# A change to a kernel

A Trainium2 kernel in raw Bass. Each change is traced through the code before it is run; then its result is given, and at the end why.

## The inputs

From the reference program:

~~~python
kernel_name = 'mk_audio_tower_d1_tok_audfeat256_r4_673788'
~~~

The reference program's inputs, by name, type and shape:

~~~text
x: float32 [64, 256, 64]
L0_tok_W_qry: float32 [64, 64]
L0_tok_W_key: float32 [64, 64]
L0_tok_v: float32 [64]
L0_tok_b: float32 [64]
L0_attn_WQ: float32 [64, 512]
L0_attn_WK: float32 [64, 512]
L0_attn_WV: float32 [64, 512]
L0_attn_Wout: float32 [512, 64]
L0_attn_bout: float32 [64]
L0_ffn_Wg: float32 [8, 64]
L0_ffn_bg: float32 [8]
L0_ffn_W1: float32 [8, 256, 64]
L0_ffn_b1: float32 [8, 256]
L0_ffn_W2: float32 [8, 64, 256]
L0_ffn_b2: float32 [8, 64]
~~~

## The kernel

This version passes the check below. Parts that the changes do not touch are left out, as marked.

~~~python
import concourse.bass as bass
import concourse.mybir as mybir
import numpy as np
from contextlib import ExitStack
F32 = mybir.dt.float32
F32R = mybir.dt.float32r
BF16 = mybir.dt.bfloat16
I32 = mybir.dt.int32
ALU = mybir.AluOpType
ACT = mybir.ActivationFunctionType
AX = mybir.AxisListType
BATCH, LENGTH, C = 64, 256, 64
WIN = 9
TOKENS = LENGTH - WIN + 1
HALF = TOKENS // 2
PAIR = 2 * TOKENS
HEADS, HP = 8, 4
EXPERTS, HID = 8, 256
# ... lines 19 to 21 left out
PADDED = 4 * QUARTER
EPS = 1e-5
ATTN_SCALE = float(np.float32(1.0) / np.sqrt(np.float32(8.0)).astype(np.float32))
RSQRT_GUESS = 0x5F3759DF
GLANCE, WINDOW, GRAM, PEAK, ATTEND = "glance", "window", "gram", "peak", "attend"
SETTLE, MIX = "settle", "mix"
LAG = {GLANCE: 0, WINDOW: 1, GRAM: 1, PEAK: 2, ATTEND: 2, SETTLE: 3, MIX: 4}
# ... lines 29 to 31 left out
BIG_ORDER = [("l1_0", MIX), ("l1_1", MIX), ("l1_2", MIX), ("l1_3", MIX), ("l1_4", MIX), ("rb0", SETTLE),
             ("rb1", SETTLE), ("l1_5", MIX), ("s0", ATTEND), ("s1", ATTEND), ("s2", ATTEND), ("s3", ATTEND),
             ("l1_6", MIX), ("s4", ATTEND), ("s5", ATTEND), ("l1_7", MIX), ("g0", GRAM), ("g1", GRAM),
             ("mx0", GRAM), ("s6", ATTEND), ("mx1", GRAM), ("yn0", MIX), ("yn1", MIX), ("s7", ATTEND),
             ("mx2", GRAM), ("mx3", GRAM), ("g2", GRAM), ("g3", GRAM), ("mx4", GRAM), ("mx5", GRAM),
             ("mx6", GRAM), ("mx7", GRAM)]
SUM_ORDER = [("l2_0", MIX), ("l2_1", MIX), ("av0", ATTEND), ("av1", ATTEND), ("l2_2", MIX), ("l2_3", MIX),
# ... lines 39 to 45 stand in the diff
                      ("pick", 16),
                      ("vplace", WIN * 32)):
    CONSTS[_name] = (_at, _at + _width)
    _at += _width
CONST_COLS = _at
CONST_KEPT = CONSTS["vplace"][0]
class Turn:
# ... lines 53 to 56 left out
    def value(self, per, plus):
        if self.j is None:
            return per * self.c + plus
        return self.j * (2 * per) + (per * self.c + plus)
    def pair(self, stage):
        return Turn(self.c - LAG[stage], self.j)
# ... lines 63 to 71 left out
class Ring:
    def __init__(self, nc, ctx, name, order, slots, banks):
        self.order, self.slots, self.banks = order, slots, banks
        self.filled = [ctx.enter_context(nc.semaphore(f"{name}_filled{n}")) for n in range(slots)]
        self.drained = [ctx.enter_context(nc.semaphore(f"{name}_drained{n}")) for n in range(slots)]
    def use(self, step, turn):
        names = [s for s, _ in self.order]
        if turn.j is None:
            n = sum(Turn(c).active(stage) for c in range(turn.c) for _, stage in self.order)
            n += sum(turn.active(stage) for _, stage in self.order[:names.index(step)])
            return n % self.slots, n // self.slots
        start = sum(Turn(c).active(stage) for c in range(STEADY) for _, stage in self.order)
        n = start + len(names) * (turn.c - STEADY) + names.index(step)
        return n % self.slots, turn.j * (2 * len(names) // self.slots) + n // self.slots
def hold(eng, sem, value):
    if not isinstance(value, int) or value > 0:
        eng.wait_ge(sem, value)
def hi_half(ap):
    return ap.bitcast(BF16).rearrange("p (n two) -> p n two", two=2)[:, :, 1]
def audio_tower(nc, io):
    ctx = ExitStack()
    with ctx:
        def sb(name, shape, dt=F32):
            return ctx.enter_context(nc.sbuf_tensor(name, shape, dt))
        def sem(name):
            return ctx.enter_context(nc.semaphore(name))
# ... lines 98 to 100 left out
        tok_v = sb("tok_v", [128, 1])
        tok_b = sb("tok_b", [128, 1])
        vplace = sb("vplace", [128, WIN, 32])
        a_hi = sb("a_hi", [128, HEADS, 2, C], F32R)
# ... lines 105 to 116 stand in the diff
        xt = sb("xt", [128, 264])
        kq = sb("kq", [128, 2, 264])
        tanh = sb("tanh", [128, WIN, PADDED])
        sc = sb("sc", [128, 128])
# ... lines 121 to 124 left out
        sn = sb("sn", [128, 4, 32])
        wt = sb("wt", [128, PADDED])
# ... lines 127 to 130 left out
        sqr = sb("sqr", [HALF, 4, C])
        nn = sb("nn", [HALF, 2, 4, C])
        nhl = sb("nhl", [HALF, 4, 2 * C], F32R)
        nst = sb("nst", [128, 2, PAIR], F32R)
        g_hi = sb("g_hi", [128, 2, HEADS, PAIR], F32R)
        g_lo = sb("g_lo", [128, 2, HEADS, PAIR], F32R)
# ... lines 137 to 141 left out
        rden = sb("rden", [128, TOKENS])
        pick = sb("pick", [128, 8, 128], BF16)
        room = sb("room", [128, 4, 8, C])
        room_flat = room[:, :, :, :].rearrange("p q e c -> p (q e c)")
        utn = room_flat[:, 0:2 * HP * TOKENS].rearrange("p (b h s) -> p b h s", b=2, h=HP)
# ... lines 147 to 156 stand in the diff
        beats = sb("beats", [HALF, 4, EXPERTS, EXPERTS])
        duel = sb("duel", [HALF, 4, EXPERTS, EXPERTS])
        rank = sb("rank", [HALF, 4, EXPERTS])
        comb = sb("comb", [HALF, 2, 4, EXPERTS])
        hid = sb("hid", [128, 4, 2, PAIR])
        yt = sb("yt", [128, EP, PAIR])
        res = sb("res", [HALF, 2, 4, C])
        psum = ctx.enter_context(nc.psum_tensor("psum", [128, 8, 512], F32))
        big = Ring(nc, ctx, "big", BIG_ORDER, 2, 2)
        sums = Ring(nc, ctx, "sums", SUM_ORDER, 2, 1)
        tok = Ring(nc, ctx, "tok", TOK_ORDER, 1, 1)
        mid = Ring(nc, ctx, "mid", MID_ORDER, 1, 1)
        def big_ps(slot):
            return psum[:, 2 * slot:2 * slot + 2, :]
        def sum_ps(slot):
            return psum[:, 4 + slot, :]
        tok_ps, mid_ps = psum[:, 6, :], psum[:, 7, :]
        def cst(name, rows=128):
            a, b = CONSTS[name]
            return const[0:rows, a:b]
        ident = cst("ident")
        wq_in = prob[0:64, 0, 0:512]
        wk_in = prob[0:64, 1, 0:512]
        wv_in = prob[0:64, 2, 0:512]
        wo_in = prob[:, 3, 0:HP * C].rearrange("p (h c) -> p h c", h=HP)
# ... lines 182 to 189 stand in the diff
        w_mapped = sem("w_mapped")
        x_loaded = [sem("x_loaded0"), sem("x_loaded1")]
        t_summed = sem("t_summed")
        tanh_done = sem("tanh_done")
        s_shifted = sem("s_shifted")
        s_exped = sem("s_exped")
        w_split = sem("w_split")
        s_normed = sem("s_normed")
        n_split = sem("n_split")
        den_loaded = [sem("den_loaded0"), sem("den_loaded1")]
        ut_done = sem("ut_done")
        den_inverted = sem("den_inverted")
        first_loaded = sem("first_loaded")
# ... lines 203 to 209 stand in the diff
        y_summed = sem("y_summed")
        out_ready = sem("out_ready")
        out_stored = [sem("out_stored0"), sem("out_stored1")]
        dve_step = sem("dve_step")
# ... lines 214 to 220 stand in the diff
                set_up()
            for c in range(1, LOOP_FROM):
                run(Turn(c))
            with eng.Fori(LOOP_FROM // 2, LOOP_TO // 2) as j:
# ... lines 225 to 229 left out
        def _(sp):
            sp.dma_start(const[:, :], io["const"][:, 0:CONST_KEPT]).then_inc(first_loaded, 16)
            sp.wait_ge(zeroed, 1)
            for w, name in ((key_w, "W_key"), (qry_w, "W_qry")):
                for b in range(2):
                    sp.dma_start(w[64 * b:64 * b + 64, 64 * b:64 * b + 64], io[name]).then_inc(first_loaded, 16)
            def set_up():
                loads = [(tok_b[0:64, :], io["b"]), (tok_b[64:128, :], io["b"]),
                         (wq_in, io["WQ"]), (wk_in, io["WK"]), (wv_in, io["WV"]),
# ... lines 239 to 249 stand in the diff
                assert len(loads) == N_LOADS
            def dram(view, turn):
                if turn.j is None:
                    return view[turn.c // 2:turn.c // 2 + 1, turn.buf]
                return view[bass.ds(turn.j + turn.c // 2, 1), turn.buf]
            def run(turn):
                if turn.active(GLANCE):
                    p = turn.pair(GLANCE)
                    if turn.j is not None or p.c >= 2:
# ... lines 259 to 263 left out
                if turn.active(PEAK):
                    p = turn.pair(PEAK)
                    slot, n = tok.use("mt", turn)
                    sp.wait_ge(tok.drained[slot], n + 1)
                    sp.dma_start(g_hi[63:64, p.buf, :, :].bitcast(F32).rearrange("o h (b s) -> o (h b) s", b=2),
                                 mneg[:, :].bitcast(F32)).then_inc(m_stored[p.buf], 16)
                if turn.active(ATTEND):
                    p = turn.pair(ATTEND)
                    sp.wait_ge(ut_done, p.value(1, 1))
# ... lines 273 to 277 left out
                if turn.active(MIX):
                    p = turn.pair(MIX)
                    sp.wait_ge(out_ready, p.value(1, 1))
# ... lines 281 to 288 left out
        def _(pool):
            def expert_sum(turn):
                p = turn.pair(MIX)
                for half in range(2):
                    slot, n = big.use(f"yn{half}", turn)
                    pool.wait_ge(big.drained[slot], n + 1)
                    q = yw[:, 2 * half:2 * half + 2]
                    step = p.value(8, 4 * half)
                    for i, width in enumerate((4, 2, 1)):
                        nc.gpsimd.tensor_tensor(q[:, :, 0:width, :], q[:, :, 0:width, :],
                                                q[:, :, width:2 * width, :], ALU.add).then_inc(y_summed, 1)
# ... lines 300 to 302 left out
                    last = nc.gpsimd.tensor_tensor(res[:, p.buf, 2 * half:2 * half + 2, :], q[:, :, 0, :],
# ... lines 304 to 306 left out
                    else:
                        last.then_inc(out_ready, 1)
                        pool.wait_ge(out_ready, p.value(1, 1))
                        pool.sem_inc(y_summed, 1)
            def query_plus_key(turn):
                p = turn.pair(GLANCE)
                slot, n = tok.use("kq", turn)
                pool.wait_ge(tok.drained[slot], n + 1)
                if turn.active(WINDOW):
                    pool.wait_ge(tok.filled[0], tok.use("sc", turn)[1] + 1)
                rows = PADDED // WIN
                q = kq[:, 1, 0:PADDED].rearrange("p (a e) -> p a e", e=WIN)
                k = kq[:, 0, 0:PADDED + WIN].rearrange("p (a e) -> p a e", e=WIN)
                for r in range(WIN):
                    t = tanh[:, r, :].rearrange("p (a e) -> p a e", e=WIN)
                    last = nc.gpsimd.tensor_tensor(t[:, :, 0:r + 1], q[:, :, 0:r + 1],
# ... lines 323 to 336 left out
        def _(act):
            act.wait_ge(loaded, 16 * N_LOADS)
            def relu(turn, e):
# ... lines 340 to 342 left out
                        s, m = sums.use(f"l2_{(e - 4) // 2}", turn)
                        act.wait_ge(sums.filled[s], m + 1)
                elif e % 2 == 0 and turn.pair(MIX).active(GLANCE) and (turn.j is not None or turn.pair(MIX).c >= 1):
# ... lines 346 to 355 stand in the diff
                    s, m = big.use("yn1", turn.ago(1))
                    act.wait_ge(big.filled[s], m + 1)
                act.wait_ge(sums.filled[slot], n + 1)
                nc.scalar.activation(yt[:, ep, :], sum_ps(slot)[:, 0:PAIR], ACT.Identity,
                                     bias=b2[:, ep:ep + 1]).then_inc(sums.drained[slot], 1)
            def scores_exp(turn, i):
                p = turn.pair(ATTEND)
                slot, n = big.use(f"s{i}", turn)
                if i % 2 == 0 and (i >= 4 or turn.j is not None or p.c >= 1):
# ... lines 365 to 367 left out
                nc.scalar.activation(prob[0:HALF, i % 4, :].rearrange("p (k n) -> p k n", k=2),
                                     big_ps(slot)[0:HALF, :, 0:PAIR], ACT.Exp).then_inc(big.drained[slot], 1)
            def attn_sums(turn, i):
                slot, n = sums.use(f"av{i}", turn)
                if i % 2 == 0 and turn.active(SETTLE):
                    s, m = big.use(f"rb{i // 2}", turn)
                    act.wait_ge(big.drained[s], m + 1)
# ... lines 375 to 377 left out
                nc.scalar.activation(ut[:, i // 2, 2 * (i % 2):2 * (i % 2) + 2, :],
                                     sum_ps(slot)[:, 0:PAIR].rearrange("p (k n) -> p k n", k=2), ACT.Copy
                                     ).then_inc(sums.drained[slot], 1)
                if i == HP - 1:
                    s, m = sums.use("av2", turn)
                    act.wait_ge(sums.drained[s], m + 1)
                    act.wait_ge(sums.drained[slot], n + 1)
                    act.sem_inc(ut_done, 1)
            def window_exp(turn):
                act.wait_ge(s_shifted, turn.pair(WINDOW).value(1, 1))
                nc.scalar.activation(sexp[:, :, :], sexp[:, :, :], ACT.Exp).then_inc(s_exped, 1)
            def residual(turn):
# ... lines 390 to 392 left out
                act.wait_ge(mid.filled[slot], n + 1)
                nc.scalar.activation(h2[:, p.buf, :, :].rearrange("p q c -> p (q c)"),
                                     mid_ps[0:HALF, 0:4 * C], ACT.Copy).then_inc(mid.drained[slot], 1)
            def norm1_cols(turn):
                p = turn.pair(WINDOW)
                if turn.j is not None or p.c >= 2:
# ... lines 399 to 402 left out
                nc.scalar.activation(nst[:, p.buf, :], tok_ps[:, 0:PAIR], ACT.Copy).then_inc(tok.drained[slot], 1)
            def norm2_cols(turn):
                p = turn.pair(SETTLE)
                slot, n = mid.use("n2st", turn)
                if turn.j is not None or p.c >= 2:
                    s, m = big.use("l1_7", turn.ago(1))
# ... lines 409 to 419 stand in the diff
            def gram_hi(turn, g):
                p = turn.pair(GRAM)
                slot, n = big.use(f"g{g}", turn)
                if g == 0 and (turn.j is not None or p.c >= 2):
# ... lines 424 to 426 left out
                nc.scalar.activation(g_hi[:, p.buf, 2 * g:2 * g + 2, :], big_ps(slot)[:, :, 0:PAIR], ACT.Copy
                                     ).then_inc(g_hi_done, 1)
            def window_tanh(turn):
                act.wait_ge(t_summed, turn.pair(GLANCE).value(1, 1))
                t = tanh[:, :, :].rearrange("p r w -> p (r w)")
                nc.scalar.activation(t, t, ACT.Tanh, bias=tok_b[:, :]).then_inc(tanh_done, 1)
            def maxima(turn):
# ... lines 434 to 438 left out
                nc.scalar.activation(mneg[:, :], tok_ps[0:16, 0:TOKENS], ACT.Copy, scale=-1.0
                                     ).then_inc(tok.drained[slot], 1)
            def run(turn):
                win, glance, gram, peak = (turn.active(s) for s in (WINDOW, GLANCE, GRAM, PEAK))
                attend, settle, mix = turn.active(ATTEND), turn.active(SETTLE), turn.active(MIX)
# ... lines 444 to 456 left out
                settle and residual(turn)
# ... lines 458 to 465 left out
                gram and gram_hi(turn, 0)
                mix and expert_out(turn, 2)
                gram and gram_hi(turn, 1)
# ... lines 469 to 475 stand in the diff
                glance and window_tanh(turn)
                attend and attn_sums(turn, 2)
                settle and gate_exp(turn)
# ... lines 479 to 481 left out
        def _(dve):
            count = {"base": 0, "n": 0}
            def link(ins):
                count["n"] += 1
                ins.then_inc(dve_step, 1)
                dve.wait_ge(dve_step, count["base"] + count["n"])
# ... lines 488 to 495 stand in the diff
            def set_up():
                dve.wait_ge(loaded, 16 * N_LOADS)
                of = cst("pick").rearrange("p (k par o) -> p k par o", par=2, o=1)
                V.tensor_copy(pick[:, :, :].rearrange("p k (par c) -> p k par c", par=2),
# ... lines 500 to 509 stand in the diff
                              ).then_inc(w_mapped, 1)
            def set_up_products():
                dve.wait_ge(w_mapped_pe, 2)
                for par in range(2):
                    last = V.tensor_scalar(a_all.rearrange("p (h k c) -> p h k c", h=HP, k=2)[:, :, par, :],
                                           psum[:, 2 + par, 0:HP * C].rearrange("p (h c) -> p h c", h=HP),
                                           ATTN_SCALE, None, ALU.mult)
                link(last)
                a_twice = a_all.rearrange("p (h o c) -> p h o c", o=1, c=C).broadcast_to([128, HEADS, 2, C])
                link(V.tensor_copy(a_hi[:, :, :, :], a_twice))
                V.tensor_tensor(a_lo[:, :, :, :], a_twice, a_hi[:, :, :, :], ALU.subtract).then_inc(w_mapped, 1)
                for par in range(2):
# ... lines 522 to 528 stand in the diff
                link(V.tensor_scalar(s[:, 1, :], s[:, 0, :], -1.0 / C, None, ALU.mult))
                ins = V.tensor_tensor(c, src, s[:, 1, :].rearrange("p (q o) -> p q o", o=1)
                                      .broadcast_to([HALF, 4, C]), ALU.add)
                if freed is None:
                    link(ins)
                else:
                    ins.then_inc(freed[0], 1)
                    dve.wait_ge(freed[0], freed[1])
                link(V.tensor_tensor(q, c, c, ALU.mult))
                link(V.tensor_reduce(s[:, 2, :], q, AX.X, ALU.add))
                link(V.tensor_scalar(s[:, 2, :], s[:, 2, :], 1.0 / C, EPS, ALU.mult, ALU.add))
                v, y, t = s[:, 2, :], s[:, 3, :], s[:, 4, :]
                link(V.tensor_single_scalar(y.bitcast(I32), v.bitcast(I32), 1, ALU.logical_shift_right))
                link(V.tensor_scalar(y.bitcast(I32), y.bitcast(I32), -1.0, float(RSQRT_GUESS), ALU.mult, ALU.add))
                for _ in range(3):
# ... lines 544 to 551 stand in the diff
                    ins = V.tensor_tensor(t[32 * n + 32:32 * n + 32 + rows, :], whole, hi_half(whole), ALU.subtract)
                    if n == 0:
                        link(ins)
                return ins
            def invert(turn):
                p = turn.pair(SETTLE)
                dve.wait_ge(den_loaded[p.buf], p.rounds(32, 32))
                if turn.j is not None or p.c >= 1:
                    s, m = big.use("rb1", turn.ago(1))
                    dve.wait_ge(big.filled[s], m + 1)
                link(V.reciprocal(rden[0:16, :], den[:, :]))
                pieces(rden, 16).then_inc(den_inverted, 1)
            def normalise(turn, b):
                if b == 0:
                    hold(dve, out_ready, turn.pair(MIX).value(1, 0))
                    if turn.j is not None or turn.pair(SETTLE).c >= 1:
                        dve.wait_ge(mid.filled[0], mid.use("op", turn.ago(1))[1] + 1)
                slot, n = big.use(f"rb{b}", turn)
                dve.wait_ge(big.filled[slot], n + 1)
                V.tensor_tensor(utn[:, b, :, :].rearrange("p (k r) s -> p k (r s)", k=2), big_ps(slot)[:, :, 0:PAIR],
                                ut[:, b, :, :].rearrange("p (k r) s -> p k (r s)", k=2), ALU.mult
                                ).then_inc(big.drained[slot], 1)
            def weigh(turn, half):
                p = turn.pair(MIX)
                slot, n = big.use(f"yn{half}", turn)
                if half == 0 and turn.active(SETTLE):
                    dve.wait_ge(mid.filled[0], mid.use("op", turn)[1] + 1)
                elif half == 0:
                    hold(dve, out_ready, p.value(1, 0))
                dve.wait_ge(comb_ready, p.value(1, 1))
                dve.wait_ge(big.filled[slot], n + 1)
                V.tensor_tensor(yw[:, 2 * half:2 * half + 2].rearrange("p q e c -> p (q e) c"),
                                big_ps(slot)[0:HALF].rearrange("p k (e c) -> p (k e) c", c=C),
                                comb[:, p.buf, 2 * half:2 * half + 2, :].rearrange("p q (e o) -> p (q e) o", o=1)
                                .broadcast_to([HALF, 16, C]), ALU.mult).then_inc(big.drained[slot], 1)
            def row_max(turn, i):
# ... lines 588 to 592 left out
                V.tensor_reduce(mx[:, st, 4 * four:4 * four + 4, b].rearrange("p (k h) -> p k h", k=2),
                                big_ps(slot)[:, :, 0:PAIR].rearrange("p k (h s) -> p k h s", h=2),
                                AX.X, ALU.max).then_inc(big.drained[slot], 1)
            def tok_copy(turn, step, to, of):
                slot, n = tok.use(step, turn)
                dve.wait_ge(tok.filled[slot], n + 1)
                V.tensor_copy(to, of).then_inc(tok.drained[slot], 1)
            def softmax_shift(turn):
# ... lines 601 to 605 left out
                V.tensor_tensor(sexp[:, :, :].rearrange("p (j b) r -> p j b r", b=2), s,
                                smax[:, :].rearrange("p (j b o) -> p j b o", b=2, o=1)
                                .broadcast_to([QUARTER, 4, 2, WIN]), ALU.subtract).then_inc(tok.drained[slot], 1)
                dve.wait_ge(tok.drained[slot], n + 1)
                dve.sem_inc(s_shifted, 1)
            def softmax_norm(turn):
                dve.wait_ge(s_exped, turn.pair(WINDOW).value(1, 1))
                link(V.tensor_reduce(ssum[:, :], sexp[:, :, :], AX.X, ALU.add))
                link(V.reciprocal(srec[:, :], ssum[:, :]))
                V.tensor_tensor(sn[0:QUARTER, :, 0:2 * WIN].rearrange("p j (b r) -> p j b r", b=2),
                                sexp[:, :, :].rearrange("p (j b) r -> p j b r", b=2),
                                srec[:, :].rearrange("p (j b o) -> p j b o", b=2, o=1)
                                .broadcast_to([QUARTER, 4, 2, WIN]), ALU.mult).then_inc(s_normed, 1)
            def window_pieces(turn):
# ... lines 620 to 623 left out
                V.tensor_copy(wt[0:32, :], tok_ps[0:32, 0:PADDED]).then_inc(tok.drained[slot], 1)
                dve.wait_ge(tok.drained[slot], n + 1)
                pieces(wt, 32).then_inc(w_split, 1)
            def band_weights(turn):
                slot, n = tok.use("rp", turn)
                dve.wait_ge(tok.filled[slot], n + 1)
                V.tensor_tensor(band[:, :, :, :].rearrange("p b t w -> p b (t w)"),
                                tok_ps[:, 0:512].rearrange("p (b w) -> p b w", b=2),
                                cst("band").rearrange("p (o w) -> p o w", o=1).broadcast_to([128, 2, 256]),
                                ALU.mult).then_inc(tok.drained[slot], 1)
            def residual(turn):
                slot, n = mid.use("op", turn)
                dve.wait_ge(mid.filled[slot], n + 1)
                V.scalar_tensor_tensor(h2t[:, :], mid_ps[:, 0:TOKENS], o_bias[:, 0:1],
                                       ht[:, turn.pair(SETTLE).buf, :], ALU.add, ALU.add
                                       ).then_inc(mid.drained[slot], 1)
            def window_out(turn):
                if turn.active(SETTLE):
                    slot, n = mid.use("op", turn)
                    dve.wait_ge(mid.drained[slot], n + 1)
                tok_copy(turn, "agg", ht[:, turn.pair(WINDOW).buf, :], tok_ps[:, 0:TOKENS])
            def norm1(turn):
# ... lines 646 to 648 left out
                if turn.j is not None or p.c >= 2:
                    s, m = sums.use("av3", turn.ago(1))
                    dve.wait_ge(sums.filled[s], m + 1)
                layer_norm(0, tok_ps[0:HALF, 0:4 * C].rearrange("p (q c) -> p q c", c=C), nn[:, p.buf], C - 1,
                           freed=(tok.drained[slot], n + 1))
                if turn.j is not None or p.c >= 1:
                    dve.wait_ge(tok.filled[0], tok.use("nst", turn.ago(1))[1] + 1)
                link(V.tensor_copy(nhl[:, :, 0:C], nn[:, p.buf]))
                V.tensor_tensor(nhl[:, :, C:2 * C], nn[:, p.buf], nhl[:, :, 0:C], ALU.subtract
                                ).then_inc(n_split, 1)
            def norm2(turn):
# ... lines 660 to 676 stand in the diff
                                .broadcast_to([HALF, 4, EXPERTS]), ALU.subtract).then_inc(gate_shifted, 1)
            def gate_top2(turn):
                p = turn.pair(SETTLE)
                every = [HALF, 4, EXPERTS, EXPERTS]
                link(V.tensor_tensor(beats[:, :, :, :],
                                     lg[:, :, :].rearrange("p q (o e) -> p q o e", o=1).broadcast_to(every),
                                     lg[:, :, :].rearrange("p q (e o) -> p q e o", o=1).broadcast_to(every),
                                     ALU.is_ge))
                link(V.tensor_tensor(duel[:, :, :, :].rearrange("p q e f -> p q (e f)"),
                                     beats[:, :, :, :].rearrange("p q e f -> p q (e f)"),
                                     cst("lower", HALF).rearrange("p (o e) -> p o e", o=1)
                                     .broadcast_to([HALF, 4, EXPERTS * EXPERTS]), ALU.mult))
                link(V.tensor_tensor(beats[:, :, :, :], duel[:, :, :, :],
                                     duel[:, :, :, :].rearrange("p q e f -> p q f e"), ALU.subtract))
# ... lines 691 to 694 left out
                dve.wait_ge(gate_exped, p.value(1, 1))
# ... lines 696 to 698 left out
                V.tensor_tensor(comb[:, p.buf], rank[:, :, :], gmax[:, :].rearrange("p (q o) -> p q o", o=1)
                                .broadcast_to([HALF, 4, EXPERTS]), ALU.mult).then_inc(comb_ready, 1)
            def gram_lo(turn, g):
                p = turn.pair(GRAM)
                slot, n = big.use(f"g{g}", turn)
                dve.wait_ge(g_hi_done, p.value(4, g + 1))
                V.tensor_tensor(g_lo[:, p.buf, 2 * g:2 * g + 2, :], big_ps(slot)[:, :, 0:PAIR],
                                g_hi[:, p.buf, 2 * g:2 * g + 2, :], ALU.subtract).then_inc(big.drained[slot], 1)
# ... lines 707 to 709 left out
            def run(turn):
                win, glance, gram = turn.active(WINDOW), turn.active(GLANCE), turn.active(GRAM)
                settle, mix = turn.active(SETTLE), turn.active(MIX)
# ... lines 713 to 760 left out
        def _(pe):
            mm = nc.tensor.matmul
            pe.wait_ge(zeroed, 2)
# ... lines 764 to 769 stand in the diff
                        last = mm(psum[:, min(k, 1), at:at + C], w[:, 128 * hp:128 * hp + 128], cst("tmap", 64),
# ... lines 771 to 777 stand in the diff
                        at = slice(hp * C, hp * C + C)
                        mm(psum[:, 2 + par, at], wq_map[r, hp].rearrange("p o c -> p (o c)"), wkv_map[r, 0, hp],
                           start=True, stop=True)
                        last = mm(psum[r, 4 + par, at], wkv_map[r, 1, hp], wo_in[r, hp, :], start=True, stop=True)
                last.then_inc(w_mapped_pe, 1)
            def flip(out, of, last=None):
                rows = of.shape[0]
                return nc.tensor.transpose(out, of, ident[0:rows, 0:rows])
            def free(ring, step, turn):
                slot, n = ring.use(step, turn)
                hold(pe, ring.drained[slot], n)
                return slot
            def ln_cols(q):
                at = (q % 2) * TOKENS + (q // 2) * HALF
                return slice(at, at + HALF)
            def inverses(turn, b):
                if b == 0:
                    pe.wait_ge(den_inverted, turn.pair(SETTLE).value(1, 1))
                slot = free(big, f"rb{b}", turn)
                for hp in range(HP):
                    last = mm(big_ps(slot)[:, hp // 2, TOKENS * (hp % 2):TOKENS * (hp % 2) + TOKENS],
                              pick[:, HP * b + hp, :], hi_half(rden[:, :]), start=True, stop=True)
                last.then_inc(big.filled[slot], 1)
            def layer1(turn, e):
                p = turn.pair(MIX)
                if e == 0:
# ... lines 804 to 813 stand in the diff
                    s, m = big.use(f"l1_{e}", turn)
                    pe.wait_ge(big.drained[s], m + 1)
                slot = free(sums, f"l2_{ep}", turn)
                for c in range(2):
                    for par in range(2):
                        e = 2 * ep + par
                        last = mm(sum_ps(slot)[64 * par:64 * par + 64, 0:PAIR], w2[:, 2 * e + c, :],
                                  hid[:, e % 4, c, :], start=(c == 0), stop=(c == 1))
                last.then_inc(sums.filled[slot], 1)
            def yn(turn, half):
                if half == 0:
                    for ep in (2, 3):
                        s, m = sums.use(f"l2_{ep}", turn)
                        pe.wait_ge(sums.drained[s], m + 1)
                slot = free(big, f"yn{half}", turn)
                for b in range(2):
                    for ep in range(EP):
                        last = flip(big_ps(slot)[0:HALF, b, 128 * ep:128 * ep + 128], yt[:, ep, ln_cols(2 * half + b)])
                last.then_inc(big.filled[slot], 1)
            def score(turn, i):
                p = turn.pair(ATTEND)
# ... lines 835 to 841 stand in the diff
                for k in range(2):
                    h = 4 * four + 2 * k
                    for g in (g_hi, g_lo):
                        last = mm(big_ps(slot)[0:HALF, k, 0:PAIR], nst[:, p.buf, keys],
                                  g[:, p.buf, h:h + 2, b * TOKENS:(b + 1) * TOKENS],
                                  start=(g is g_hi), stop=(g is g_lo))
                last.then_inc(big.filled[slot], 1)
            def attend_sum(turn, i):
                p = turn.pair(ATTEND)
                b = i // 2
                for tt in range(2):
                    s, m = big.use(f"s{2 * i + tt}", turn)
                    pe.wait_ge(big.drained[s], m + 1)
                slot = free(sums, f"av{i}", turn)
# ... lines 856 to 861 left out
            def row_max(turn, i):
                p = turn.pair(GRAM)
                four, b, st = i // 4, i // 2 % 2, i % 2
                if i % 4 == 0:
                    pe.wait_ge(g_hi_done, p.value(4, 2 * four + 2))
                slot = free(big, f"mx{i}", turn)
                for h in range(4):
                    at = b * TOKENS + st * (TOKENS - 128)
# ... lines 870 to 873 left out
            def window_scores(turn):
                if turn.j is None and turn.c == 1:
                    pe.wait_ge(w_mapped, 1)
                pe.wait_ge(tanh_done, turn.pair(WINDOW).value(1, 1))
# ... lines 878 to 883 left out
            def window_rows(turn):
                free(tok, "scn", turn)
                flip(tok_ps[:, 0:128], sc[:, :]).then_inc(tok.filled[0], 1)
            def window_weights(turn):
                pe.wait_ge(s_normed, turn.pair(WINDOW).value(1, 1))
# ... lines 889 to 892 left out
            def window_spread(turn):
                free(tok, "rp", turn)
                pe.wait_ge(w_split, turn.pair(WINDOW).value(1, 1))
# ... lines 896 to 916 left out
            def project(turn):
                for g in range(2):
                    s, m = big.use(f"rb{g}", turn)
                    pe.wait_ge(big.drained[s], m + 1)
                free(mid, "op", turn)
                for hp in range(HP):
                    for b in range(2):
                        last = mm(mid_ps[64 * b:64 * b + 64, 0:TOKENS], o_w[:, hp, :],
                                  utn[:, b, hp, :], start=(hp == 0), stop=(hp == HP - 1))
                last.then_inc(mid.filled[0], 1)
            def h2_rows(turn):
                free(mid, "h2n", turn)
                for half in range(2):
                    last = flip(mid_ps[0:HALF, 128 * half:128 * half + 128], h2t[:, half * HALF:(half + 1) * HALF])
                last.then_inc(mid.filled[0], 1)
            def norm1_cols(turn):
                pe.wait_ge(n_split, turn.pair(WINDOW).value(1, 1))
                free(tok, "nst", turn)
                for q in range(4):
# ... lines 936 to 960 stand in the diff
                for k in range(2):
                    for w in (a_hi, a_lo):
                        last = mm(big_ps(slot)[:, k, 0:PAIR], w[:, 2 * g + k, :, :].rearrange("p o c -> p (o c)"),
                                  nst[:, turn.pair(GRAM).buf, :], start=(w is a_hi), stop=(w is a_lo))
                last.then_inc(big.filled[slot], 1)
            def x_cols(turn):
                p = turn.pair(GLANCE)
                pe.wait_ge(x_loaded[p.buf], p.rounds(32, 32))
                free(tok, "xt", turn)
                for lt in range(2):
                    last = flip(tok_ps[:, 128 * lt:128 * lt + 128],
# ... lines 972 to 978 left out
            def maxima(turn):
                for i in (6, 7):
                    s, m = big.use(f"mx{i}", turn.ago(1))
                    pe.wait_ge(big.drained[s], m + 1)
                free(tok, "mt", turn)
                for st in range(2):
                    at = st * (TOKENS - 128)
                    last = flip(tok_ps[0:16, at:at + 128], mx[:, st].rearrange("p h b -> p (h b)"))
                last.then_inc(tok.filled[0], 1)
            def run(turn):
                win, glance, gram_on, peak = (turn.active(s) for s in (WINDOW, GLANCE, GRAM, PEAK))
                attend, settle, mix = turn.active(ATTEND), turn.active(SETTLE), turn.active(MIX)
# ... lines 991 to 1026 left out
                settle and norm2_cols(turn)
                attend and score(turn, 6)
                glance and x_cols(turn)
                gram_on and row_max(turn, 1)
                settle and gate(turn)
                mix and yn(turn, 0)
                mix and yn(turn, 1)
# ... lines 1034 to 1040 stand in the diff
                attend and attend_sum(turn, 2)
                gram_on and row_max(turn, 4)
                gram_on and row_max(turn, 5)
                attend and attend_sum(turn, 3)
# ... lines 1045 to 1047 left out
def constants():
    out = np.zeros((128, CONST_COLS), np.float32)
    def put(name, a):
        lo, hi = CONSTS[name]
        out[:a.shape[0], lo:hi] = a.reshape(a.shape[0], -1)
    put("ident", np.eye(128, dtype=np.float32))
    p, lt, w = np.ogrid[0:128, 0:2, 0:128]
# ... lines 1055 to 1060 left out
    tmap = np.eye(C, dtype=np.float32)
# ... lines 1062 to 1066 left out
    put("rankmax", np.broadcast_to(np.arange(EXPERTS, dtype=np.float32) - (EXPERTS - 1 - 2), (128, EXPERTS)))
    row, r, m = np.ogrid[0:128, 0:WIN, 0:32]
    put("vplace", (m == (row // 64) * WIN + r).astype(np.float32))
    return out
def kernel(x, L0_tok_W_qry, L0_tok_W_key, L0_tok_v, L0_tok_b, L0_attn_WQ, L0_attn_WK, L0_attn_WV, L0_attn_Wout,
           L0_attn_bout, L0_ffn_Wg, L0_ffn_bg, L0_ffn_W1, L0_ffn_b1, L0_ffn_W2, L0_ffn_b2):
    import concourse.bacc as bacc
    from concourse.bass_utils import run_bass_kernel_spmd
    def lay(a, axes=None, shape=None):
        a = np.asarray(a)
        a = a if axes is None else a.transpose(axes)
        return np.ascontiguousarray(a if shape is None else a.reshape(shape))
    col = (-1, 1)
    arrays = {
# ... lines 1081 to 1089 stand in the diff
    }
    nc = bacc.Bacc("TRN2", target_bir_lowering=False, num_devices=1)
    io = {name: nc.dram_tensor(f"in_{name}", a.shape, F32, kind="ExternalInput").ap() for name, a in arrays.items()}
    io["out"] = nc.dram_tensor("out", (BATCH, TOKENS, C), F32, kind="ExternalOutput").ap()
    audio_tower(nc, io)
    r = run_bass_kernel_spmd(nc, [{f"in_{name}": a for name, a in arrays.items()}], core_ids=[0])
    return r.results[0]["out"]
~~~

## The check

Each version is built for the chip and then run in the instruction-level simulator with its race detector on. The run must end, and the outputs must be finite and agree with the reference within bounds. A version can fail by a data race, a semaphore race, a deadlock, NaN or inf, wrong values, a read of memory that it has not written, or a refusal by the build. The simulator fills memory that was never written with NaN and refuses most reads of bytes that still belong to an earlier tile.

## Change 1, to the kernel above

~~~diff
--- before.py
+++ after.py
@@ -39,7 +39,7 @@
              ("av2", ATTEND), ("av3", ATTEND)]
 TOK_ORDER = [("sc", WINDOW), ("scn", WINDOW), ("mt", PEAK), ("et", WINDOW), ("rp", WINDOW), ("agg", WINDOW),
              ("hn", WINDOW), ("nst", WINDOW), ("xt", GLANCE), ("kq", GLANCE)]
-MID_ORDER = [("op", SETTLE), ("h2n", SETTLE), ("n2st", SETTLE), ("gate", SETTLE), ("gaten", SETTLE)]
+MID_ORDER = [("op", SETTLE), ("h2n", SETTLE), ("n2st", SETTLE), ("gate", SETTLE)]
 CONSTS = {}
 _at = 0
 for _name, _width in (("ident", 128), ("band", 256), ("spread", 512), ("tmap", 64), ("lower", 64), ("rankmax", 8),
@@ -105,12 +105,8 @@
         a_lo = sb("a_lo", [128, HEADS, 2, C], F32R)
         o_w = sb("o_w", [128, HP, C])
         o_bias = sb("o_bias", [128, 1])
-        g_whi = sb("g_whi", [128, 128], F32R)
-        g_wlo = sb("g_wlo", [128, 128], F32R)
-        g_b = sb("g_b", [128, 1])
-        w1_hi = sb("w1_hi", [128, EXPERTS * HID], F32R)
-        w1_lo = sb("w1_lo", [128, EXPERTS * HID], F32R)
-        b1 = sb("b1", [128, 2 * EXPERTS])
+        g_w = sb("g_w", [C, EXPERTS])
+        w1 = sb("w1", [128, EXPERTS, 128])
         w2 = sb("w2", [128, 2 * EXPERTS, C])
         b2 = sb("b2", [128, EP])
         xin = sb("xin", [128, 2, 2, 2, C])
@@ -147,10 +143,8 @@
         yw = room[0:HALF]
         h2t = sb("h2t", [128, TOKENS])
         h2 = sb("h2", [HALF, 2, 4, C])
-        n2 = sqr
-        n2hl = sb("n2hl", [HALF, 4, 2 * C], F32R)
-        n2st = sb("n2st", [128, 2, PAIR], F32R)
-        gt = sb("gt", [128, PAIR])
+        n2 = sb("n2", [HALF, 4, 2 * C])
+        n2st = sb("n2st", [128, 2, PAIR])
         lg = sb("lg", [HALF, 4, EXPERTS])
         gmax = sb("gmax", [HALF, 4])
         gexp = sb("gexp", [HALF, 4, EXPERTS])
@@ -182,8 +176,8 @@
         a_all = ut[:, 0, :, :].rearrange("p h s -> p (h s)")[:, 0:HEADS * C]
         wq_map = room_flat[:, 0:2 * HP * C].rearrange("p (h k c) -> p h k c", h=HP, k=2)
         wkv_map = room_flat[:, 2 * HP * C:4 * HP * C].rearrange("p (k h c) -> p k h c", k=2, h=HP)
-        g_w = hid[:, 3, 0, 0:128]
-        w1_in = hid[:, 0:3, :, :].rearrange("p a b n -> p (a b n)")[:, 0:EXPERTS * HID]
+        g_in = hid[0:C, 3, 0, 0:EXPERTS]
+        w1_in = hid[0:C, 0:3, :, :].rearrange("p a b n -> p (a b n)")[:, 0:EXPERTS * HID]
         zeroed = sem("zeroed")
         loaded = sem("loaded")
         w_mapped_pe = sem("w_mapped_pe")
@@ -203,7 +197,7 @@
         g_hi_done = sem("g_hi_done")
         m_stored = [sem("m_stored0"), sem("m_stored1")]
         h2_ready = sem("h2_ready")
-        n2_split = sem("n2_split")
+        n2_ready = sem("n2_ready")
         gate_shifted = sem("gate_shifted")
         gate_exped = sem("gate_exped")
         comb_ready = sem("comb_ready")
@@ -214,7 +208,7 @@
         x_v = io["x"].rearrange("(j u b) (lt p) c -> j u p lt b c", u=2, b=2, p=128)
         out_v = io["out"].rearrange("(j u b) (half r) c -> j u r half b c", u=2, b=2, r=HALF)
         block = ctx.enter_context(nc.Block())
-        N_LOADS, FIRST_LOADS = 19, 5
+        N_LOADS, FIRST_LOADS = 18, 5
         def turns(eng, run, set_up=None):
             run(Turn(0))
             if set_up is not None:
@@ -239,11 +233,11 @@
                          (tok_v[0:64, :], io["v"]), (tok_v[64:128, :], io["v"]),
                          (vplace[:, :, :], io["const"][:, CONST_KEPT:].rearrange("p (r m) -> p r m", m=32)),
                          (wo_in, io["Wout"].rearrange("(h p) c -> p h c", p=128)),
-                         (w1_in[0:64, :], io["W1T"]), (w1_in[64:128, :], io["W1T"]), (b1[:, :], io["b1T"]),
+                         (w1_in, io["W1T"]),
+                         (w1[C - 1:C, :, :], io["b1"][0:1]), (w1[2 * C - 1:2 * C, :, :], io["b1"][1:2]),
                          (o_bias[0:64, :], io["bout"]), (o_bias[64:128, :], io["bout"]),
                          (w2[:, :, :], io["W2T"]), (b2[:, :], io["b2T"]),
-                         (g_w[0:64, 0:EXPERTS], io["WgT"]), (g_w[64:128, 0:EXPERTS], io["WgT"]),
-                         (g_b[0:EXPERTS, :], io["bg"])]
+                         (g_in, io["WgT"]), (g_w[C - 1:C, :], io["bg"])]
                 sp.wait_ge(zeroed, 2)
                 for to, of in loads:
                     sp.dma_start(to, of).then_inc(loaded, 16)
@@ -346,10 +340,8 @@
                     s, m = sums.use(f"l2_{2 + e // 2}", turn.ago(1))
                     act.wait_ge(sums.filled[s], m + 1)
                 act.wait_ge(big.filled[slot], n + 1)
-                for c in range(2):
-                    last = nc.scalar.activation(hid[:, e % 4, c, :], big_ps(slot)[:, c, 0:PAIR], ACT.Relu,
-                                                bias=b1[:, 2 * e + c:2 * e + c + 1])
-                last.then_inc(big.drained[slot], 1)
+                nc.scalar.activation(hid[:, e % 4, :, :], big_ps(slot)[:, :, 0:PAIR], ACT.Relu
+                                     ).then_inc(big.drained[slot], 1)
             def expert_out(turn, ep):
                 slot, n = sums.use(f"l2_{ep}", turn)
                 if ep == 0 and (turn.j is not None or turn.pair(MIX).c >= 1):
@@ -409,11 +401,6 @@
                     act.wait_ge(big.filled[s], m + 1)
                 act.wait_ge(mid.filled[slot], n + 1)
                 nc.scalar.activation(n2st[:, p.buf, :], mid_ps[:, 0:PAIR], ACT.Copy).then_inc(mid.drained[slot], 1)
-            def gate_bias(turn):
-                slot, n = mid.use("gate", turn)
-                act.wait_ge(mid.filled[slot], n + 1)
-                nc.scalar.activation(gt[:, :], mid_ps[:, 0:PAIR], ACT.Identity, bias=g_b[:, :]
-                                     ).then_inc(mid.drained[slot], 1)
             def gate_exp(turn):
                 act.wait_ge(gate_shifted, turn.pair(SETTLE).value(1, 1))
                 nc.scalar.activation(gexp[:, :, :], gexp[:, :, :], ACT.Exp).then_inc(gate_exped, 1)
@@ -469,7 +456,6 @@
                 mix and expert_out(turn, 3)
                 settle and norm2_cols(turn)
                 attend and scores_exp(turn, 6)
-                settle and gate_bias(turn)
                 attend and scores_exp(turn, 7)
                 gram and gram_hi(turn, 2)
                 gram and gram_hi(turn, 3)
@@ -488,8 +474,10 @@
             V = nc.vector
             V.memset(key_w[:, :], 0.0)
             V.memset(qry_w[:, :], 0.0).then_inc(zeroed, 1)
-            for t in (wt[:, :], rden[:, :], xt[:, :], kq[:, :, :], sc[:, :], sn[:, :, :], g_w, g_b[:, :]):
+            for t in (wt[:, :], rden[:, :], xt[:, :], kq[:, :, :], sc[:, :], sn[:, :, :]):
                 V.memset(t, 0.0)
+            for o in (1, 2):
+                V.memset(n2[:, :, o * C - 1:o * C], 1.0)
             V.memset(nn[:, :, :, C - 1:C], 1.0).then_inc(zeroed, 1)
             dve.wait_ge(zeroed, 2)
             dve.wait_ge(first_loaded, 16 * FIRST_LOADS)
@@ -500,10 +488,12 @@
                               of.broadcast_to([128, 8, 2, C]))
                 V.tensor_scalar(vplace[:, :, :], vplace[:, :, :], tok_v[:, 0:1], None,
                                 ALU.mult).then_inc(w_mapped, 1)
-                for hi, lo, of in ((w1_hi, w1_lo, w1_in), (g_whi, g_wlo, g_w)):
-                    link(V.tensor_copy(hi[:, :], of))
-                    V.tensor_tensor(lo[:, :], of, hi[:, :], ALU.subtract).then_inc(w_mapped, 1)
                 dve.wait_ge(w_mapped_pe, 1)
+                V.tensor_copy(g_w[0:C - 1, :], psum[0:C - 1, 6, 0:EXPERTS])
+                for c in range(2):
+                    rows = slice(64 * c, 64 * c + C - 1)
+                    last = V.tensor_copy(w1[rows, :, :].rearrange("p (k e) n -> p k (e n)", k=2), psum[rows, 2:4, :])
+                last.then_inc(w_mapped, 1)
                 V.tensor_copy(wq_map[:, :, :, :], psum[:, 0, 0:HP * C].rearrange("p (h o c) -> p h o c", h=HP, o=1)
                               .broadcast_to([128, HP, 2, C]))
                 V.tensor_copy(wkv_map[:, :, :, :].rearrange("p k h c -> p (k h c)"), psum[:, 1, 0:2 * HP * C]
@@ -522,7 +512,7 @@
                     last = V.tensor_copy(o_w[64 * par:64 * par + 64, :, :].rearrange("p h c -> p (h c)"),
                                          psum[64 * par:64 * par + 64, 4 + par, 0:HP * C])
                 last.then_inc(w_mapped, 1)
-            def layer_norm(which, src, to, width, freed=None):
+            def layer_norm(which, src, to, width, freed=None, ready=None):
                 s = stat[:, which]
                 c, q = cen[:, :, :], sqr[:, :, :]
                 link(V.tensor_reduce(s[:, 0, :], src, AX.X, ALU.add))
@@ -544,8 +534,17 @@
                     link(V.scalar_tensor_tensor(t, y, -0.5, y, ALU.mult, ALU.mult))
                     link(V.tensor_tensor(t, t, v, ALU.mult))
                     link(V.scalar_tensor_tensor(y, t, 1.5, y, ALU.add, ALU.mult))
-                link(V.tensor_tensor(to[:, :, 0:width], c[:, :, 0:width],
-                                     y.rearrange("p (q o) -> p q o", o=1).broadcast_to([HALF, 4, width]), ALU.mult))
+                if ready is None:
+                    link(V.tensor_tensor(to[:, :, 0:width], c[:, :, 0:width],
+                                         y.rearrange("p (q o) -> p q o", o=1).broadcast_to([HALF, 4, width]),
+                                         ALU.mult))
+                else:
+                    twice = [HALF, 4, 2, width]
+                    V.tensor_tensor(to.rearrange("p q (o c) -> p q o c", o=2)[:, :, :, 0:width],
+                                    c[:, :, 0:width].rearrange("p q (o c) -> p q o c", o=1).broadcast_to(twice),
+                                    y.rearrange("p (q o z) -> p q o z", o=1, z=1).broadcast_to(twice),
+                                    ALU.mult).then_inc(ready[0], 1)
+                    dve.wait_ge(ready[0], ready[1])
             def pieces(t, rows):
                 for n in range(2):
                     whole = t[32 * n:32 * n + rows, :]
@@ -660,17 +659,13 @@
                 p = turn.pair(SETTLE)
                 slot, n = mid.use("h2n", turn)
                 dve.wait_ge(mid.drained[slot], n + 1)
-                layer_norm(1, h2[:, p.buf], n2, C)
                 if turn.j is not None or p.c >= 1:
                     dve.wait_ge(mid.filled[0], mid.use("n2st", turn.ago(1))[1] + 1)
-                link(V.tensor_copy(n2hl[:, :, 0:C], n2[:, :, :]))
-                V.tensor_tensor(n2hl[:, :, C:2 * C], n2[:, :, :], n2hl[:, :, 0:C], ALU.subtract
-                                ).then_inc(n2_split, 1)
+                layer_norm(1, h2[:, p.buf], n2[:, :, :], C - 1, ready=(n2_ready, p.value(1, 1)))
             def gate_scores(turn):
-                slot, n = mid.use("gaten", turn)
+                slot, n = mid.use("gate", turn)
                 dve.wait_ge(mid.filled[slot], n + 1)
-                V.tensor_copy(lg[:, :, :], mid_ps[0:HALF, :].rearrange("p (q e) -> p q e", q=4)[:, :, 0:EXPERTS]
-                              ).then_inc(mid.drained[slot], 1)
+                V.tensor_copy(lg[:, :, :].rearrange("p q e -> p (q e)"), mid_ps[0:HALF, 0:4 * EXPERTS]).then_inc(mid.drained[slot], 1)
                 dve.wait_ge(mid.drained[slot], n + 1)
                 link(V.tensor_reduce(gmax[:, :], lg[:, :, :], AX.X, ALU.max))
                 V.tensor_tensor(gexp[:, :, :], lg[:, :, :], gmax[:, :].rearrange("p (q o) -> p q o", o=1)
@@ -764,6 +759,13 @@
             pe.wait_ge(first_loaded, 16 * FIRST_LOADS)
             def set_up():
                 pe.wait_ge(loaded, 16 * N_LOADS)
+                tmap = cst("tmap", 64)
+                mm(tok_ps[0:64, 0:EXPERTS], tmap, g_in, start=True, stop=True)
+                of = w1_in.rearrange("p (e c n) -> p e c n", e=EXPERTS, c=2)
+                for c in range(2):
+                    for k in range(4):
+                        mm(psum[64 * c:64 * c + 64, 2 + k // 2, k % 2 * 256:k % 2 * 256 + 256], tmap,
+                           of[:, 2 * k:2 * k + 2, c, :], start=True, stop=True)
                 for k, w in enumerate((wq_in, wk_in, wv_in)):
                     for hp in range(HP):
                         at = hp * C if k == 0 else ((k - 1) * HP + hp) * C
@@ -771,7 +773,7 @@
                                   start=True, stop=True)
                 last.then_inc(w_mapped_pe, 1)
             def set_up_products():
-                pe.wait_ge(w_mapped, 4)
+                pe.wait_ge(w_mapped, 3)
                 for par in range(2):
                     r = slice(64 * par, 64 * par + 64)
                     for hp in range(HP):
@@ -804,10 +806,8 @@
                     pe.wait_ge(mid.drained[0], mid.use("n2st", turn.ago(1))[1] + 1)
                 slot = free(big, f"l1_{e}", turn)
                 for c in range(2):
-                    at = slice((2 * e + c) * 128, (2 * e + c + 1) * 128)
-                    for w in (w1_hi, w1_lo):
-                        last = mm(big_ps(slot)[:, c, 0:PAIR], w[:, at], n2st[:, p.buf, :],
-                                  start=(w is w1_hi), stop=(w is w1_lo))
+                    at = slice(64 * c, 64 * c + 64)
+                    last = mm(big_ps(slot)[:, c, 0:PAIR], w1[at, e, :], n2st[at, p.buf, :], start=True, stop=True)
                 last.then_inc(big.filled[slot], 1)
             def layer2(turn, ep):
                 for e in (2 * ep, 2 * ep + 1):
@@ -835,7 +835,7 @@
                 b, four, tt = i // 4, i // 2 % 2, i % 2
                 keys = slice(b * TOKENS + tt * HALF, b * TOKENS + (tt + 1) * HALF)
                 if i == 0 and turn.pair(ATTEND).c == 0 and turn.j is None:
-                    pe.wait_ge(w_mapped, 6)
+                    pe.wait_ge(w_mapped, 5)
                 if i == 0:
                     pe.wait_ge(m_stored[p.buf], p.rounds(16, 16))
                 slot = free(big, f"s{i}", turn)
@@ -936,25 +936,21 @@
                     last = flip(tok_ps[:, ln_cols(q)], nhl[:, q, :].bitcast(F32))
                 last.then_inc(tok.filled[0], 1)
             def norm2_cols(turn):
-                pe.wait_ge(n2_split, turn.pair(SETTLE).value(1, 1))
+                pe.wait_ge(n2_ready, turn.pair(SETTLE).value(1, 1))
                 free(mid, "n2st", turn)
                 for q in range(4):
-                    last = flip(mid_ps[:, ln_cols(q)], n2hl[:, q, :].bitcast(F32))
+                    last = flip(mid_ps[:, ln_cols(q)], n2[:, q, :])
                 last.then_inc(mid.filled[0], 1)
             def gate(turn):
                 free(mid, "gate", turn)
                 buf = turn.pair(SETTLE).buf
-                mm(mid_ps[:, 0:PAIR], g_whi[:, :], n2st[:, buf, :], start=True, stop=False)
-                mm(mid_ps[:, 0:PAIR], g_wlo[:, :], n2st[:, buf, :], start=False, stop=True
-                   ).then_inc(mid.filled[0], 1)
-            def gate_rows(turn):
-                free(mid, "gaten", turn)
                 for q in range(4):
-                    last = flip(mid_ps[0:HALF, 128 * q:128 * (q + 1)], gt[:, ln_cols(q)])
+                    last = mm(mid_ps[0:HALF, EXPERTS * q:EXPERTS * q + EXPERTS], n2st[0:C, buf, ln_cols(q)], g_w[:, :],
+                              start=True, stop=True)
                 last.then_inc(mid.filled[0], 1)
             def gram(turn, g):
                 if g == 0 and turn.j is None and turn.c == 1:
-                    pe.wait_ge(w_mapped, 5)
+                    pe.wait_ge(w_mapped, 4)
                 if g == 0:
                     pe.wait_ge(tok.drained[0], tok.use("nst", turn)[1] + 1)
                 slot = free(big, f"g{g}", turn)
@@ -1034,7 +1030,6 @@
                 glance and keys_queries(turn)
                 attend and score(turn, 7)
                 gram_on and row_max(turn, 2)
-                settle and gate_rows(turn)
                 gram_on and row_max(turn, 3)
                 gram_on and gram(turn, 2)
                 gram_on and gram(turn, 3)
@@ -1081,9 +1076,9 @@
         "x": lay(x), "W_qry": lay(L0_tok_W_qry), "W_key": lay(L0_tok_W_key), "v": lay(L0_tok_v, None, col),
         "b": lay(L0_tok_b, None, col), "WQ": lay(L0_attn_WQ), "WK": lay(L0_attn_WK), "WV": lay(L0_attn_WV),
         "Wout": lay(L0_attn_Wout), "bout": lay(L0_attn_bout, None, col),
-        "WgT": lay(L0_ffn_Wg, (1, 0)), "bg": lay(L0_ffn_bg, None, col),
+        "WgT": lay(L0_ffn_Wg, (1, 0)), "bg": lay(L0_ffn_bg, None, (1, -1)),
         "W1T": lay(L0_ffn_W1, (2, 0, 1), (C, EXPERTS * HID)),
-        "b1T": lay(np.asarray(L0_ffn_b1).reshape(2 * EXPERTS, 128), (1, 0)),
+        "b1": lay(np.asarray(L0_ffn_b1).reshape(EXPERTS, 2, 128), (1, 0, 2)),
         "W2T": lay(np.asarray(L0_ffn_W2).reshape(EXPERTS, C, 2, 128), (3, 0, 2, 1), (128, 2 * EXPERTS, C)),
         "b2T": lay(np.asarray(L0_ffn_b2).reshape(EP, 128), (1, 0)),
         "const": constants(),
~~~

### Trace

1. The hunks in order.
- MID_ORDER loses "gaten" (bank 7 ring).
- g_whi, g_wlo, g_b, w1_hi, w1_lo and b1 go. g_w [64,8] and w1 [128,8,128] come.
- n2 becomes its own [124,4,128] buffer; n2st becomes F32; n2hl and gt go.
- g_in and w1_in are views of hid rows 0:64.
- n2_split is renamed n2_ready. N_LOADS goes from 19 to 18, with a new load list.
- relu becomes one instruction. gate_bias goes, with its call.
- The memsets lose g_w and g_b and gain the n2 ones columns.
- DVE set_up copies from banks 6, 2 and 3 into g_w and w1.
- layer_norm gains `ready`; norm2 and gate_scores change.
- PE set_up gains matmuls into tok_ps (bank 6) and banks 2 and 3. The w_mapped thresholds drop by one.
- layer1 uses 64-row halves; norm2_cols and gate change; gate_rows goes with its call.
- The host arrays bg, b1T and b1 change.

2. Load count. Dropped: one W1T copy, b1T, two WgT copies and one bg, which is five. Added: two b1 rows, g_in and the bg row, which is four. 19 - 5 + 4 = 18, which agrees with `N_LOADS, FIRST_LOADS = 18, 5`.

3. w_mapped count. DVE now increments at vplace (1), after the w1 copies (2), after wkv_map (3), a_lo (4) and o_w (5). The waits are 1 in window_scores, 3 in set_up_products, 4 in gram and 5 in score. Each names the same producer as before.

4. Mid ring. Filled and drained per turn: op (DVE drains), h2n (ACT), n2st (ACT), gate (DVE). There are four fills and four drains, and `use` computes from the list length, so the count per steady pair of turns is 8. Both the gaten fill and the gate_bias drain are gone. No wait on either name remains in the printed lines.

5. Set-up weight layout. For c = 0, 1 and k = 0..3 the output is `psum[64 * c:64 * c + 64, 2 + k // 2, k % 2 * 256:...]`, fed by experts 2k and 2k+1. k = 0 gives bank 2 columns 0:256; k = 1 gives bank 2 columns 256:512; k = 3 gives bank 3 columns 256:512. DVE reads `psum[rows, 2:4, :]` as [63, 2, 512] into w1 viewed as (k=2, 4*128=512), so experts 0..3 come from bank 2 and 4..7 from bank 3. The layout matches. Each matmul has start=True and nothing accumulates, so clearing the bank's bits is harmless. Row 63 and row 127 of w1 come by DMA from b1 [2,8,128], and DVE writes rows 0:63 and 64:127, disjoint from them.

6. Are banks 2 and 3 reused too early? set_up_products writes `psum[:, 2 + par, at]` after w_mapped reaches 3, and the w1 copies end before increment 2. That is ordered.

7. norm2. The ones at columns 63 and 127 are memset at the start, and layer_norm writes only 0:63 of each half. The output AP is [124,4,2,63], three free dimensions. The previous turn's transposes read n2 until the n2st fill, and `dve.wait_ge(mid.filled[0], mid.use("n2st", turn.ago(1))[1] + 1)` stands before the write. n2_ready goes up once a turn and both engines wait for p.value(1,1). This closes.

8. layer1. c = 0 uses rows 0:64 and c = 1 rows 64:128 of w1 and n2st, so these are two row tiles. The Trainium skill's PSUM page warns that different row tiles must not write one bank at the same time; here c = 0 goes to bank 2*slot and c = 1 to 2*slot+1, and a slot is reused only after `free`. The gate matmuls have K = 64, M = 124 and N = 8 at columns 8q, and gate_scores reads columns 0:32, a matching layout.

9. The remaining new access is bank 6: `mm(tok_ps[0:64, 0:EXPERTS], tmap, g_in, ...)`. Who owns bank 6 then? `turns` runs `run(Turn(0))` and then `set_up()`. In turn 0 GLANCE is active (lag 0), so PE fills the tok ring for "xt" (x_cols) and then "kq" (keys_queries). Both are in tok_ps, since `tok_ps, mid_ps = psum[:, 6, :], psum[:, 7, :]`. The DVE drain of kq is a read of bank 6 that ends in an increment of tok.drained; Pool waits for it in query_plus_key.

10. What does PE wait for between its kq matmuls and the new matmul? The printed set_up has only `pe.wait_ge(loaded, 16 * N_LOADS)`. No `free(tok, ...)` stands before it. Can loaded imply the kq drain? SP issues those loads after `sp.wait_ge(zeroed, 2)`, and zeroed is raised by the opening memsets, before DVE's turn 0. SP's turn 0 loads only x, and its printed guard waits only from p.c >= 2. So loaded can reach 288 while DVE has not finished reading kq. DVE's own wait on loaded comes after its turn 0, which orders DVE and not PE.

11. The conflict is therefore a TensorE write to bank 6, partitions 0:64, against a VectorE read of bank 6 for kq, with no semaphore path. Could the kq columns miss 0:8? The keys_queries body is left out. Even disjoint columns would collide, since the PSUM page of the Trainium skill says that any two engines on one bank and quadrant at once raise PSUM_COLLISION. The earlier set-up wrote only banks 0 to 5, owned by the big and sums rings, whose first stages have lag 1 or more, so turn 0 never touched them.

12. Is there a second conflict on the other side of that bank? DVE reads it in `V.tensor_copy(g_w[0:C - 1, :], psum[0:C - 1, 6, 0:EXPERTS])` after w_mapped_pe reaches 1. In turn 1 PE fills "sc" in bank 6. `free(tok, "sc")` counts ring drains, and the g_w copy does not increment tok.drained. window_scores waits for w_mapped 1, which is the vplace increment, issued before the g_w copy, and for tanh_done, an ACT event that does not follow the copy. So sc may overwrite the gate weights before they are copied, unless set_up_products, which waits for w_mapped 3, is issued earlier in turn 1. That call stands in left-out lines. The separate `wait_ge(w_mapped, 1)` in window_scores suggests that it comes later, but this is not settled.

13. Other operands: relu reads two banks into hid [128,2,496] with no bias, which is legal for ScalarE. The partition starts 0 and 64 are legal for the copies. The hid views end in PE's set-up reads, long before the first relu.

14. Weighing. Layout, counts and rings agree. The fault is the borrowed bank 6 in set-up: step 11 stands on printed lines and is met first; step 12 is probable and in the same bank. A benign timing could still give right values, since loading takes microseconds, but the ordering is missing on every schedule. The forecast is that the race detector reports a data race on PSUM bank 6 between PE's set-up matmul and DVE's kq copy, or between DVE's g_w copy and the next fill.

Verdict before the run: it fails with a data race (chance of passing: 10 in 100).

### Result

The version failed with a data race.

~~~text
PsumBankConflict: PSUM bank conflict (core 0): PE WRITE(psum) and the earlier DVE READ(psum) both use PSUM bank 6, partitions 0-31, and nothing orders them: the earlier instruction is DVE instruction #13 and engine PE is only synchronized with DVE instructions through #12.
Prior Instruction I-1423 : DVE TensorCopy wait:S[tok_filled0]>=2 out=[dt.float32@kq_set:[[528, 128], [264, 2], [1, 256]]] in=[dt.float32@psum_set+3072:[[4096, 128], [1, 512]]]  update:S[tok_drained0]++1
Current Instruction I-3229 :  PE Matmult wait:S[loaded]>=288 out=[dt.float32@psum_set+3072:[[4096, 64], [1, 8]]] in=[dt.float32@hid_set+2976:[[3968, 64], [1, 8]], dt.float32@const_set+896:[[1048, 64], [1, 64]]] start_tensor_calc=True stop_tensor_calc=True tile_size=(64, 64) tile_position=(0, 0) 
~~~

## Trying a fix

Steps 9 to 11 found this. The PE Matmult that waits for S[loaded]>=288 writes bank 6; DVE instruction #13, the TensorCopy into kq, reads it, and PE is synchronized only through #12. Moving the gate product to idle bank 7 also removes the hazard that step 12 suspects.

~~~diff
--- before.py
+++ after.py
@@ -490,5 +490,5 @@
                                 ALU.mult).then_inc(w_mapped, 1)
                 dve.wait_ge(w_mapped_pe, 1)
-                V.tensor_copy(g_w[0:C - 1, :], psum[0:C - 1, 6, 0:EXPERTS])
+                V.tensor_copy(g_w[0:C - 1, :], mid_ps[0:C - 1, 0:EXPERTS])
                 for c in range(2):
                     rows = slice(64 * c, 64 * c + C - 1)
@@ -761,5 +761,5 @@
                 pe.wait_ge(loaded, 16 * N_LOADS)
                 tmap = cst("tmap", 64)
-                mm(tok_ps[0:64, 0:EXPERTS], tmap, g_in, start=True, stop=True)
+                mm(mid_ps[0:64, 0:EXPERTS], tmap, g_in, start=True, stop=True)
                 of = w1_in.rearrange("p (e c n) -> p e c n", e=EXPERTS, c=2)
                 for c in range(2):
~~~

Bank 7 belongs to the mid ring, whose steps are all SETTLE with lag 3, so turn 0 never uses it. The g_w copy follows w_mapped_pe and precedes the third w_mapped increment, which PE awaits before later products and long before the first op fill. No semaphore count moves. The remaining risk is a second fault in the rewritten gate, layer1 or left-out bookkeeping of DVE steps; the printed counts agree, so a pass is likely. Chance of passing: 86 in 100.

The patched version passed the check.

The pass confirms that the bank 7 accesses are ordered and the set-up weights come out right; the patched version was not run on a chip. It cures the fault: bank 7 is idle until "op", and no wait is added or lost. It gives up nothing of the change. The two lines form one move, and neither was run alone. A wait in PE's `set_up` for the kq drain would order the reported pair too, but it would leave the second conflict of step 12 open; it was not run.

## Why change 1 failed

The deciding rule is on the PSUM page of the Trainium skill: accesses by two engines to one bank and quadrant must be ordered. A chip that overlapped them would raise `PSUM_COLLISION`, and a matmul that came early would overwrite columns 0:8 of the kq product in bank 6, on partitions 0:64, before DVE had copied them. Before the change the printed set-up products stayed in banks 0 to 5, which turn 0 does not use, so `loaded` was enough. How often timing permits the overlap was not run.

The trace in hindsight. Steps 9 to 11 decided it, and they hold. The message settles step 11's open question about the columns: the read spans all 512, so the bytes overlap as well. Step 12's second conflict, "sc" over the gate weights before the `g_w` copy, rested on left-out lines for the place of `set_up_products`; the failing run stopped earlier and does not settle it. The patched version does not have it, since the copy now reads bank 7. The counts stand: 18 loads, `w_mapped` waits of 1, 3, 4 and 5.

To carry over. When set-up code borrows a PSUM bank that a ring owns, check which turns run before the set-up and whether the writing engine's write is ordered after that ring's last drain, and whether the ring's next fill is ordered after the set-up's last read of the bank. A wait on a load semaphore orders nothing with the drain unless the loads themselves depend on it.
